# A change to a kernel

A Trainium2 kernel in raw Bass. Each change is traced through the code before it is run; then its result is given, and at the end why.

## The inputs

From the reference program:

~~~python
kernel_name = 'mk_gps_d1_gnn_r8_59c911'
~~~

The reference program's inputs, by name, type and shape:

~~~text
x: float32 [1250, 768]
src: int32 [21250]
dst: int32 [21250]
L0_gnn_norm_g: float32 [768]
L0_gnn_norm_b: float32 [768]
L0_gnn_W1: float32 [768, 768]
L0_gnn_a_src1: float32 [4, 192]
L0_gnn_a_dst1: float32 [4, 192]
L0_gnn_b1: float32 [768]
L0_gnn_W2: float32 [768, 192]
L0_gnn_a_src2: float32 [2, 96]
L0_gnn_a_dst2: float32 [2, 96]
L0_gnn_b2: float32 [192]
L0_gnn_Wu: float32 [960, 768]
L0_gnn_bu: float32 [768]
L0_mix_kqv_w: float32 [2304, 768]
L0_mix_kqv_b: float32 [2304]
L0_mix_proj_w: float32 [768, 768]
L0_mix_proj_b: float32 [768]
L0_mix_w: float32 [12, 32, 64]
L0_ffn_router_w: float32 [8, 768]
L0_ffn_w1: float32 [8, 256, 768]
L0_ffn_w2: float32 [8, 768, 256]
~~~

## The kernel

This version passes the check below. Parts that the changes do not touch are left out, as marked.

~~~python
import math
from contextlib import ExitStack
import concourse.bass as bass
from concourse import mybir
P = 128
def gps_layer(nc, x, src, dst, norm_g, norm_b, W1, a_src1, a_dst1, b1, W2, a_src2, a_dst2, b2, Wu, bu,
              kqvT, kq_b, v_b, projT, proj_b, mix_w, routerT, w1T, w2T, out):
    F32, F32R, BF16 = mybir.dt.float32, mybir.dt.float32r, mybir.dt.bfloat16
    I32, U32 = mybir.dt.int32, mybir.dt.uint32
    ALU, ACT, AX = mybir.AluOpType, mybir.ActivationFunctionType, mybir.AxisListType
    N, D = x.shape
    NT = -(-N // P)
    T = NT * P
# ... lines 14 to 16 left out
    H1, C1 = a_src1.shape
    H2, C2 = a_src2.shape
    MH, HD, M = mix_w.shape
    E, _, FI = w1T.shape
    GR = src.shape[1]
# ... lines 22 to 26 left out
    CHUNKS = [(0, 512), (512, 512), (1024, 256)]
    S1, S2 = C1 + 2, C2 + 2
    NK2 = D // C2
    EPS, MIX_EPS, SLOPE = 1e-5, 1e-8, 0.2
# ... lines 31 to 34 left out
    with ctx:
        def sb(name, shape, dt=F32):
            return ctx.enter_context(nc.sbuf_tensor("sb_" + name, shape, dt))
        ident, ones = sb("ident", [P, P]), sb("ones", [P, P])
        before = sb("before", [P, P])
# ... lines 40 to 48 left out
        row_b = sb("row_b", [P, D])
        b2_r, as2_r, ad2_r = (accb[:, i * H2 * C2:(i + 1) * H2 * C2] for i in range(3))
        lfs, big = sb("lfs", [P, 1]), sb("big", [P, 1])
        wk = sb("wk", [P, KD, 2 * M])
        wq = sb("wq", [P, KD, P])
        negk = sb("negk", [P, 2 * M])
        negq = sb("negq", [P, 2, P])
        KVb, KVd = sb("KVb", [P, 3, 256]), sb("KVd", [P, 3, MH])
        rD = sb("rD", [P, MH])
# ... lines 58 to 65 stand in the diff
        prob, pm, sel, gate = (sb(n, [P, NT, E]) for n in ("prob", "pm", "sel", "gate"))
        iota8, iota8i = sb("iota8", [P, E]), sb("iota8i", [P, E], I32)
        r10, run = sb("r10", [P, NT]), sb("run", [P, E])
        END = 229344
        BASE = END - 178560 - 8160
        def at(name, off, shape, dt=F32):
            return nc.alloc_sbuf_tensor_at(name, shape, dt, offset=BASE + off)
        EARLY = 178560
        names = ("key", "key_off", "match")
        key, key_off, match = (at(n, EARLY + 672 * i, [P, GR]) for i, n in enumerate(names))
        slot_ix = at("slot_ix", EARLY + 2016, [P, GR], U32)
        src_c, dst_c = (at(n, EARLY + 2688 + 672 * i, [P, GR], I32) for i, n in enumerate(("src_c", "dst_c")))
# ... lines 78 to 83 stand in the diff
        xrow = at("xrow", 61440, [P, NT, D])
        VW = P + 1
        v_sb = at("v_sb", 61440, [P, NT, KD, VW])
        kp = at("kp", 92480, [P, NT, MH * M])
        qpT = at("qpT", 92480, [P, 3, T])
# ... lines 89 to 99 left out
        nrm = [row_t, row_b]
        h1 = at("h1", 0, [P, NT, H1, S1])
        cnt = [at(f"cnt{i}", 31040 + 5120 * i, [P, T]) for i in range(NT)]
        tT = [[at(f"tT{i}{j}", TAIL + 3072 * (2 * i + j), [P, KD, P], F32R) for j in range(2)] for i in range(2)]
        as1_r = at("as1_r", TAIL + 12288, [P, D])
# ... lines 105 to 112 stand in the diff
        w2g_hi = at("w2g_hi", 148800, [C2, NK2, H2 * C2], F32R)
        w2g_lo = at("w2g_lo", 154944, [C2, NK2, H2 * C2], F32R)
# ... lines 115 to 127 stand in the diff
        o2T = [[at(f"o2T{i}{j}", 92480 + 1024 * (2 * i + j), [C2, 2, P], F32R) for j in range(2)] for i in range(2)]
        lgT = at("lgT", 170304, [E, T])
        yrow = [at(f"yrow{i}", 96576 + 3072 * i, [P, D]) for i in range(2)]
        W1B = KD * FI * 4
# ... lines 132 to 140 left out
        bank = [ctx.enter_context(nc.psum_tensor(f"bank{i}", [P, 512], F32)) for i in range(8)]
        def dram(name, shape):
            return nc.dram_tensor(name, shape, F32).ap()
        table = [dram(f"table{i}", (TAB + P, 1)) for i in range(2)]
# ... lines 145 to 152 stand in the diff
            return ctx.enter_context(nc.semaphore(name))
        bank_full = [sem(f"bank_full{i}") for i in range(8)]
        bank_free = [sem(f"bank_free{i}") for i in range(8)]
        consts_in, edges_in, rows_in = sem("consts_in"), sem("edges_in"), sem("rows_in")
# ... lines 157 to 163 left out
        key_done, key_out = sem("key_done"), sem("key_out")
# ... lines 165 to 173 left out
        dots_done, s_out, a_in = sem("dots_done"), sem("s_out"), sem("a_in")
        cnt_in = [sem(f"cnt_in{i}") for i in range(NT)]
        rD_done = sem("rD_done")
# ... lines 177 to 190 stand in the diff
        f_hi_done, f_split = sem("f_hi_done"), sem("f_split")
        hT_hi_done, hT_done = sem("hT_hi_done"), sem("hT_done")
        out_sent = sem("out_sent")
        groups, order = {}, []
        def reserve(*name):
            groups[name] = (len(order) % 8, len(order) // 8)
            order.append(name)
# ... lines 198 to 228 left out
        reserve("yA", 0), reserve("yB", 0)
        for t in range(NT):
            if t + 1 < NT:
                reserve("yA", t + 1), reserve("yB", t + 1)
            reserve("yT", t, 0), reserve("yT", t, 1)
            for dt in pen_tiles(t):
                for j in range(3):
# ... lines 236 to 241 stand in the diff
        reserve("oT", 0, 0), reserve("oT", 0, 1)
        for t in range(NT):
            if t + 1 < NT:
                reserve("oT", t + 1, 0), reserve("oT", t + 1, 1)
# ... lines 246 to 254 stand in the diff
        reserve("o2T", 0)
        for t in range(NT):
            if t + 1 < NT:
                reserve("o2T", t + 1)
            reserve("fin", t, 0), reserve("fin", t, 1)
        for t in range(NT):
            reserve("y2T", t, 0), reserve("y2T", t, 1)
# ... lines 262 to 266 left out
        def chunk_tiles(c):
            s, w = CHUNKS[c]
            return range(s // P, (s + w) // P)
# ... lines 270 to 278 left out
        def take(eng, *name):
            b, used = groups[name]
            if used:
                eng.wait_ge(bank_free[b], used)
            return bank[b]
        def finished(eng, *name):
            b, used = groups[name]
            eng.wait_ge(bank_full[b], used + 1)
            return bank[b]
        def evacuated(eng, *name):
            b, used = groups[name]
            eng.wait_ge(bank_free[b], used + 1)
# ... lines 291 to 297 left out
        def full(*name):
            return bank_full[groups[name][0]]
        def free(*name):
            return bank_free[groups[name][0]]
# ... lines 302 to 312 left out
        N_CONST = 5 + 2 * MH
        block = ctx.enter_context(nc.Block())
        @block.sync
        def _(sp):
# ... lines 317 to 328 left out
            sp.dma_start(kqb_c[:, :], kq_b).then_inc(consts_in, 16)
            for r, v in ((accb, bu), (row_t, proj_b), (row_b, v_b)):
                sp.dma_start(r[:, :], v.broadcast_to([P, D])).then_inc(consts_in, 16)
            sp.wait_ge(blank_done, 9)
            for h in range(MH):
                m, p0 = h // 2, HD * (h % 2)
                sp.dma_start(wk[p0:p0 + HD, m, M * (h % 2):M * (h % 2 + 1)], mix_w[h]).then_inc(consts_in, 16)
                f0 = 64 * (m % 2) + M * (h % 2)
                sp.dma_start(wq[p0:p0 + HD, m, f0:f0 + M], mix_w[h]).then_inc(consts_in, 16)
            sp.dma_start(rw_raw[:, :, :], routerT.rearrange("(k p) e -> p k e", p=P)).then_inc(consts_in, 16)
            for i in range(1, 3):
                load_half(i)
            sp.wait_ge(key_out, 32)
            evacuated_all(sp, "xT")
            keys = key_d.rearrange("(c g) p -> c (g p)", g=KC)
            for c in range(NCH):
                if c >= KR:
                    sp.wait_ge(match_done, (c - KR + 1) * KC)
                sp.dma_start(keyrow[c % KR][:, :], keys[c:c + 1, :].broadcast_to([P, KC * P])).then_inc(keyrow_in[c % KR], 16)
# ... lines 348 to 353 left out
            sp.dma_start(nrm[0][:, :], norm_g.broadcast_to([P, D])).then_inc(rows_in, 16)
            sp.dma_start(nrm[1][:, :], norm_b.broadcast_to([P, D])).then_inc(rows_in, 16)
# ... lines 356 to 381 left out
            sp.dma_start(as1_r[:, :], a_src1.rearrange("(o h) c -> o (h c)", o=1).broadcast_to([P, D])).then_inc(rows_in, 16)
            sp.dma_start(row_t[:, :], a_dst1.rearrange("(o h) c -> o (h c)", o=1).broadcast_to([P, D])).then_inc(rows_in, 16)
            sp.dma_start(row_b[:, :], b1.broadcast_to([P, D])).then_inc(rows_in, 16)
            for r, v in ((b2_r, b2), (as2_r, a_src2.rearrange("(o h) c -> o (h c)", o=1)),
                         (ad2_r, a_dst2.rearrange("(o h) c -> o (h c)", o=1))):
                sp.dma_start(r, v.broadcast_to([P, H2 * C2])).then_inc(rows_in, 16)
# ... lines 388 to 390 left out
            for t in range(NT + 1):
                if t < NT:
                    if t >= 2:
                        sp.wait_ge(acc_out[t % 2], 16 * (t // 2))
                    sp.dma_start(accbuf[t % 2][:, :], acc_d[t * P:(t + 1) * P, :]).then_inc(acc_in[t % 2], 16)
                if t:
                    evacuated(sp, "pj", t - 1, 0), evacuated(sp, "pj", t - 1, 1)
                    sp.dma_start(acc_d[(t - 1) * P:t * P, :], accbuf[(t - 1) % 2][:, :]).then_inc(acc_out[(t - 1) % 2], 16)
            for i in range(2):
                sp.wait_ge(acc_out[i], 16 * (NT // 2))
            finished(sp, *LAST_USE[-1])
            sp.dma_start(w2g_raw[:, :, :], W2.rearrange("(k p) n -> p k n", p=C2)).then_inc(g_in, 16)
            sp.dma_start(wuo_raw[:, :, :], Wu[D:, :].rearrange("(k p) n -> p k n", p=C2)).then_inc(g_in, 16)
# ... lines 404 to 422 left out
        def _(pool):
# ... lines 424 to 434 left out
            for half in range(2):
                r, c = slice(HD * half, HD * (half + 1)), M * half
                pool.wait_ge(consts_done, 4 + 3 * half)
                nc.gpsimd.memset(negk[r, c:c + M], -0.5).then_inc(consts_done, 1)
# ... lines 439 to 451 stand in the diff
                for g in range(c * KC, (c + 1) * KC):
                    if g >= 2:
                        pool.wait_ge(scattered[g % 2], 16 * (g // 2))
# ... lines 455 to 457 left out
            for i in range(2):
                pool.wait_ge(scattered[i], 16 * GR // 2)
# ... lines 460 to 470 left out
            for i in range(NT):
                r = slice(i * P, (i + 1) * P)
                pool.wait_ge(cnt_in[i], 32)
                nc.gpsimd.tensor_tensor(cnt[i][:, r], cnt[i][:, r], ident[:, :], ALU.add).then_inc(cnt_done, 1)
            evacuated(pool, "scT")
            pool.dma_start(s_d, srow[:, :]).then_inc(s_out, 16)
            pool.wait_ge(s_out, 16)
            finished(pool, "h1", NT - 1, 1)
            for h in range(H1):
                pool.dma_start(a_row[h][:, :], row_of(s_d, h)).then_inc(a_in, 16)
            evacuated(pool, "mT")
            pool.dma_start(m_d, mrow[:, :]).then_inc(m_out, 16)
            pool.wait_ge(m_out, 16)
# ... lines 484 to 504 stand in the diff
        def split_half_lo(dve, i):
            dve.wait_ge(w_hi_done, i + 1)
            nc.vector.tensor_tensor(w_lo[i % 3][:, :, :], w_raw[i % 3][:, :, :], w_hi[i % 3][:, :, :].bitcast(F32),
                                    ALU.subtract).then_inc(w_split, 1)
# ... lines 509 to 511 left out
        def _(act):
            steps = [0]
            def step(ins):
                steps[0] += 1
                ins.then_inc(act_step, 1)
                act.wait_ge(act_step, steps[0])
            def hi_part(dst_hi, src_ap, *name):
                finished(act, *name)
                nc.scalar.activation(dst_hi, src_ap, ACT.Copy).then_inc(hi_done, 1)
            def root(n, var):
# ... lines 522 to 529 stand in the diff
            split_half_hi(act, 2)
            act.wait_ge(consts_in, 16 * N_CONST)
            act.wait_ge(bias_done, 2)
            def channels(j, name, col, w):
                b = finished(act, *name)
                step(nc.scalar.activation(kq[j % 2][0][:, 0:w], b[:, 0:w], ACT.Identity, bias=kqb_c[:, col:col + 1]))
                nc.scalar.activation(kq[j % 2][1][:, 0:w], kq[j % 2][0][:, 0:w], ACT.Square).then_inc(free(*name), 1)
            def k_features(hf, c, m):
# ... lines 538 to 540 left out
                nc.scalar.activation(kp[:, s // P:s // P + n, 64 * m:64 * (m + 1)],
                                     b[:, 0:64 * n].rearrange("p (t f) -> p t f", t=n), ACT.Exp,
                                     bias=lfs[:, 0:1]).then_inc(free("kf", hf, c, m), 1)
# ... lines 544 to 552 left out
            def q_features(c, g):
                s, w = CHUNKS[c]
                b = finished(act, "qf", c, g)
                nc.scalar.activation(qpT[:, g, s:s + w], b[:, 0:w], ACT.Exp, bias=lfs[:, 0:1]).then_inc(free("qf", c, g), 1)
# ... lines 557 to 571 left out
            def h1_out(t):
                for hf in range(2):
                    b = finished(act, "h1", t, hf)
                    nc.scalar.activation(h1[:, t, 2 * hf:2 * hf + 2, 0:C1],
                                         b[:, 0:HALF].rearrange("p (h c) -> p h c", h=2), ACT.Copy).then_inc(free("h1", t, hf), 1)
# ... lines 577 to 587 left out
            def mask(pen_t, name, dt, j):
                b = finished(act, name, dt, j)
                w = 512 if j < 2 else 256
                nc.scalar.activation(pen_t[:, 512 * j:512 * j + w], b[:, 0:w], ACT.Relu, scale=-BIG,
                                     bias=big[:, 0:1]).then_inc(free(name, dt, j), 1)
            def y_rows(t):
# ... lines 594 to 597 left out
                for h in range(MH):
                    b, c = (bA, HD * h) if h < 8 else (bB, HD * (h - 8))
                    ins = nc.scalar.activation(ysb[:, HD * h:HD * (h + 1)], b[:, c:c + HD], ACT.Copy, scale=rD[:, h:h + 1])
                    if h == 7:
                        ins.then_inc(free("yA", t), 1)
                ins.then_inc(free("yB", t), 1)
            y_rows(0)
            for t in range(NT):
# ... lines 606 to 609 left out
                if t == 0:
                    split_half_hi(act, P0 + 1)
                if t + 1 < NT:
                    y_rows(t + 1)
                for dt in pen_tiles(t):
                    if dt >= 2:
# ... lines 616 to 646 stand in the diff
            nc.scalar.activation(rw_hi[:, :, :], rw_raw[:, :, :], ACT.Copy).then_inc(g_hi_done, 1)
            def h2_out(t):
                b = finished(act, "w2", t)
                nc.scalar.activation(h2[:, t, :, 0:C2], b[:, 0:H2 * C2].rearrange("p (h c) -> p h c", h=H2),
                                     ACT.Copy).then_inc(free("w2", t), 1)
            for t in range(NT):
                for h in range(2):
                    hi_part(oT[t % 2][0][:, 4 * h:4 * h + 4, :],
                            psum("oT", t, h)[0:C2, :].rearrange("p (k t) -> p k t", k=4), "oT", t, h)
                if t == 0:
                    evacuated_all(act, "agg")
                for j in range(3):
                    mask(pen_all[t], "pen2", t, j)
                if t:
# ... lines 661 to 669 stand in the diff
                hi_part(o2T[t % 2][0][:, :, :], psum("o2T", t)[0:C2, 0:2 * P].rearrange("p (k t) -> p k t", k=2), "o2T", t)
            root(3, nt1[:, :])
            def expert_hi(e):
                act.wait_ge(f_in[e % 2], 32 * (e // 2 + 1))
                nc.scalar.activation(f1_hi[e % 2][:, :, :], f1_raw[e % 2][:, :, :], ACT.Copy).then_inc(f_hi_done, 1)
                nc.scalar.activation(f2_hi[e % 2][:, :, :], f2_raw[e % 2][:, :, :], ACT.Copy).then_inc(f_hi_done, 1)
# ... lines 676 to 679 left out
            for c, (s, w) in enumerate(CHUNKS):
                b = finished(act, "lgT", c)
                nc.scalar.activation(lgT[:, s:s + w], b[0:E, 0:w], ACT.Copy).then_inc(free("lgT", c), 1)
# ... lines 683 to 685 left out
            for j, (e, c) in enumerate(EC):
# ... lines 687 to 690 left out
                for m in range(2):
# ... lines 692 to 694 left out
                    nc.scalar.activation(sbuf[g % 3][:, 0:w], b[:, 0:w], ACT.Silu).then_inc(free("H", e, c, m), 1)
                    evacuated(act, "H", e, c, m)
                    nc.scalar.activation(hT[j % 2][0][:, m, 0:w], sbuf[g % 3][:, 0:w], ACT.Copy).then_inc(hT_hi_done, 1)
# ... lines 698 to 701 left out
        def _(dve):
            steps = [0]
            def step(ins):
                steps[0] += 1
                ins.then_inc(dve_step, 1)
                dve.wait_ge(dve_step, steps[0])
            def lo_part(dst_lo, src_ap, dst_hi, *name):
                dve.wait_ge(hi_done, hi_count[name])
                nc.vector.tensor_tensor(dst_lo, src_ap, dst_hi.bitcast(F32), ALU.subtract).then_inc(free(*name), 1)
# ... lines 711 to 729 left out
            nc.vector.scalar_tensor_tensor(out=key[:, :], in0=src_c[:, :], scalar=float(T), in1=dst_c[:, :],
                                           op0=ALU.mult, op1=ALU.add).then_inc(key_done, 1)
            b = finished(dve, "keyT")
            step(nc.vector.tensor_copy(keyT[:, 0, :], b[:, 0:P]))
            nc.vector.tensor_copy(keyT[0:GR - P, 1, :], b[0:GR - P, P:2 * P]).then_inc(free("keyT"), 1)
# ... lines 735 to 737 left out
            step(nc.vector.tensor_scalar(key_off[:, :], key[:, :], trash_c[:, 0:1], None, ALU.subtract))
            step(nc.vector.tensor_copy(iota8[:, :], iota8i[:, :]))
            for t in range(NT):
                dve.wait_ge(x_in[t], 16 if t < NT - 1 else 32)
                tile_stats(xrow, t, mv)
            inv_std(mv, rs1)
# ... lines 744 to 751 stand in the diff
            dve.wait_ge(consts_in, 16 * N_CONST)
            nc.vector.tensor_tensor(accb[:, :], accb[:, :], row_t[:, :], ALU.add).then_inc(accb_done, 1)
            def compare_chunk(c):
                dve.wait_ge(keyrow_in[c % KR], 16 * (c // KR + 1))
                for k in range(KC):
                    g = c * KC + k
                    chunk = keyrow[c % KR][:, k * P:(k + 1) * P]
                    nc.vector.scalar_tensor_tensor(
                        out=chunk, in0=chunk, scalar=key[:, g:g + 1], in1=before[:, :],
                        op0=ALU.is_equal, op1=ALU.mult, accum_out=match[:, g:g + 1]).then_inc(match_done, 1)
# ... lines 762 to 773 left out
            for hf in range(2):
                for t in range(NT):
                    b = finished(dve, "v", hf, t)
                    nc.vector.tensor_tensor(
                        v_sb[:, t, 3 * hf:3 * hf + 3, 0:P], b[:, 0:HALF].rearrange("p (k c) -> p k c", k=3),
                        row_b[:, hf * HALF:(hf + 1) * HALF].rearrange("p (k c) -> p k c", k=3),
                        ALU.add).then_inc(free("v", hf, t), 1)
                    if t == 5:
                        split_half_lo(dve, 4 + hf)
            for g in range(3):
                b = finished(dve, "kv", g)
                for j in range(4):
# ... lines 786 to 788 left out
                    step(ins) if j < 3 else ins.then_inc(free("kv", g), 1)
# ... lines 790 to 797 left out
            for t in range(NT):
                step(nc.vector.scalar_tensor_tensor(out=x2[:, t, :], in0=x2[:, t, :], scalar=mv2[:, t, 0:1],
                                                    in1=nrm[0][:, :], op0=ALU.subtract, op1=ALU.mult))
                nc.vector.scalar_tensor_tensor(out=x2[:, t, :], in0=x2[:, t, :], scalar=rs2[:, t:t + 1],
                                               in1=nrm[1][:, :], op0=ALU.mult, op1=ALU.add).then_inc(xg_done, 1)
            split_half_lo(dve, 7)
            dve.wait_ge(accb_done, 1)
            def u_out_tile(hf, t):
# ... lines 806 to 810 left out
                nc.vector.tensor_tensor(u, u, b[:, 0:HALF], ALU.add).then_inc(free("u", hf, t), 1)
# ... lines 812 to 837 left out
            nc.vector.tensor_scalar(a02[:, :, :], scol[:, 0:H1, :], SLOPE, None, ALU.mult).then_inc(dots_done, 1)
            b = finished(dve, "scT")
            nc.vector.tensor_copy(srow[:, :], b[0:2 * H1 * NT, 0:P]).then_inc(free("scT"), 1)
# ... lines 841 to 846 left out
            def project_out(t):
                dve.wait_ge(acc_in[t % 2], 16 * (t // 2 + 1))
                for hf in range(2):
                    a = accbuf[t % 2][:, hf * HALF:(hf + 1) * HALF]
                    b = finished(dve, "pj", t, hf)
                    nc.vector.tensor_tensor(a, a, b[:, 0:HALF], ALU.add).then_inc(free("pj", t, hf), 1)
            maxima = [0]
            def masked_max(pen_t, rows_a, hs, dt):
                if maxima[0]:
                    dve.wait_ge(max_done, maxima[0])
                maxima[0] += 1
                for h in hs:
# ... lines 859 to 861 left out
                    step(ins) if h != hs[-1] else ins.then_inc(max_done, 1)
            y_tile(0)
            for t in range(NT):
# ... lines 865 to 873 left out
                for dt in pen_tiles(t):
                    if dt == 0:
                        dve.wait_ge(a_in, 16 * H1)
                    for j in range(3):
                        evacuated(dve, "pen", dt, j)
                    masked_max(pen[dt % 2], a_row, range(H1), dt)
            project_out(NT - 1)
# ... lines 881 to 901 stand in the diff
                        finished(dve, stage, h, nbank - 1)
                    else:
                        dve.wait_ge(p_used, (h0 + h) * (NT - 1) + st + 1)
                def scores(i):
                    h, st = seq[i]
                    g = h0 * NT + i
# ... lines 908 to 916 stand in the diff
                    pv = b[:, 0:per * stride].rearrange("p (d c) -> p d c", d=per)
                    step(nc.vector.reciprocal(rec[:, 0:per], pv[:, :, chans]))
                    for d in range(per):
                        ins = nc.vector.scalar_tensor_tensor(
                            out=out_rows(h, per * i + d), in0=pv[:, d, 0:chans], scalar=rec[:, d:d + 1],
                            in1=bias_r[:, h * chans:(h + 1) * chans], op0=ALU.mult, op1=ALU.add)
                        step(ins) if d < per - 1 else ins.then_inc(free(stage, h, i), 1)
# ... lines 924 to 930 stand in the diff
                    early = h > 0 and st == 1
                    if i + 1 < len(seq) and not early:
                        scores(i + 1)
                    dve.wait_ge(e_done, h0 * NT + i + 1)
                    nc.vector.scalar_tensor_tensor(out=pbuf[i % 3][:, :], in0=pbuf[i % 3][:, :], scalar=2.0,
                                                   in1=cnt[st][:, :], op0=ALU.min, op1=ALU.mult).then_inc(p_done, 1)
                    for k in out_at.get(st, ()) if h else ():
# ... lines 938 to 949 stand in the diff
            nc.vector.tensor_tensor(rw_lo[:, :, :], rw_raw[:, :, :], rw_hi[:, :, :].bitcast(F32), ALU.subtract).then_inc(g_split, 1)
            for t in range(NT + 1):
                if t < NT:
                    for h in range(2):
                        s = (slice(None), slice(4 * h, 4 * h + 4))
                        lo_part(oT[t % 2][1][s], psum("oT", t, h)[0:C2, :].rearrange("p (k t) -> p k t", k=4),
                                oT[t % 2][0][s], "oT", t, h)
                if t:
                    evacuated(dve, "w2", t - 1)
# ... lines 959 to 974 stand in the diff
                            o2T[t % 2][0][:, :, :], "o2T", t)
                if t == 0:
                    dve.wait_ge(x1_in, 16 * NT)
                if t:
                    for hf in range(2):
                        a = x1[:, t - 1, hf * HALF:(hf + 1) * HALF]
                        b = finished(dve, "fin", t - 1, hf)
                        nc.vector.tensor_tensor(a, a, b[:, 0:HALF], ALU.add).then_inc(free("fin", t - 1, hf), 1)
# ... lines 983 to 985 left out
            def expert_lo(e):
                dve.wait_ge(f_hi_done, 2 * e + 1)
                nc.vector.tensor_tensor(f1_lo[e % 2][:, :, :], f1_raw[e % 2][:, :, :], f1_hi[e % 2][:, :, :].bitcast(F32),
                                        ALU.subtract).then_inc(f_split, 1)
                dve.wait_ge(f_hi_done, 2 * e + 2)
                nc.vector.tensor_tensor(f2_lo[e % 2][:, :, :], f2_raw[e % 2][:, :, :], f2_hi[e % 2][:, :, :].bitcast(F32),
                                        ALU.subtract).then_inc(f_split, 1)
            for t in range(NT + 1):
                if t < NT:
                    if t >= 2:
                        finished(dve, "y2T", t - 2, 1)
                    nc.vector.tensor_scalar(yrow[t % 2][:, :], x1[:, t, :], mv3[:, t, 0:1], rs2[:, t:t + 1],
                                            ALU.subtract, ALU.mult).then_inc(y2_done, 1)
# ... lines 999 to 1008 left out
            nc.vector.tensor_tensor(prob[:, :, :], lg, over_e(r10[:, :]), ALU.subtract).then_inc(free("logits"), 1)
# ... lines 1010 to 1012 left out
            nc.vector.tensor_tensor(prob[:, :, :], prob[:, :, :], over_e(r10[:, :]), ALU.mult).then_inc(prob_done, 1)
# ... lines 1014 to 1031 left out
            nc.vector.tensor_scalar(run[:, :], b[:, 0:E], 1.0, 1.0 - 0.9, ALU.subtract, ALU.mult).then_inc(free("imp"), 1)
# ... lines 1033 to 1040 left out
            def expert_out(e, t):
                for hf in range(2):
                    a = x1[:, t, hf * HALF:(hf + 1) * HALF]
                    b = finished(dve, "O", e, t, hf)
                    nc.vector.scalar_tensor_tensor(out=a, in0=b[:, 0:HALF], scalar=gate[:, t, e:e + 1], in1=a,
                                                   op0=ALU.mult, op1=ALU.add).then_inc(free("O", e, t, hf), 1)
            g = 0
            for j in range(len(EC) + 1):
                if j < len(EC):
                    e, c = EC[j]
                    w = CHUNKS[c][1]
                    for m in range(2):
                        dve.wait_ge(hT_hi_done, g + 1)
                        nc.vector.tensor_tensor(hT[j % 2][1][:, m, 0:w], sbuf[g % 3][:, 0:w],
                                                hT[j % 2][0][:, m, 0:w].bitcast(F32), ALU.subtract).then_inc(hT_done, 1)
# ... lines 1056 to 1063 left out
        def _(pe):
            def mm(o, l, r, first, last):
                return nc.tensor.matmul(o, l, r, start=first, stop=last)
# ... lines 1067 to 1070 left out
            def transposes(name, piece, n, channels=P):
# ... lines 1072 to 1074 left out
                ins.then_inc(full(*name), 1)
# ... lines 1076 to 1079 left out
            nc.tensor.transpose(b[0:GR - P, P:2 * P], key[:, P:GR], ident[:, :]).then_inc(full("keyT"), 1)
# ... lines 1081 to 1088 left out
            def k_features(j):
# ... lines 1090 to 1096 left out
                ins.then_inc(full("kf", hf, c, m), 1)
            pe.wait_ge(consts_in, 16 * N_CONST)
            for j, (hf, c, m) in enumerate(K_MAIN):
# ... lines 1100 to 1107 left out
                ins.then_inc(full("k", hf, c, m), 1)
# ... lines 1109 to 1111 left out
            def token_rows(stage, i0, hf, t):
# ... lines 1113 to 1116 left out
                ins.then_inc(full(stage, hf, t), 1)
# ... lines 1118 to 1122 left out
            for g in range(3):
# ... lines 1124 to 1127 left out
                ins.then_inc(full("kv", g), 1)
            def q_features(j):
# ... lines 1130 to 1135 left out
                ins.then_inc(full("qf", c, m // 2) if m % 2 else q_part, 1)
            pe.wait_ge(w_split, Q0 + 2)
            for j, (c, m) in enumerate(Q_MAIN):
# ... lines 1139 to 1142 left out
                ins.then_inc(full("q", c, m), 1)
# ... lines 1144 to 1149 left out
            def ring_rows(stage, i0, t):
                for hf in range(2):
# ... lines 1152 to 1155 left out
                    ins.then_inc(full(stage, t, hf), 1)
            for t in range(NT + 1):
# ... lines 1158 to 1161 left out
                if t:
                    evacuated(pe, "gT", t - 1, 0), evacuated(pe, "gT", t - 1, 1)
                    ring_rows("h1", A0, t - 1)
            pe.wait_ge(dots_done, 1)
# ... lines 1166 to 1171 stand in the diff
                mm(b[:, 0:256], qpT[:, 0, s], KVb[:, 0, :], True, True)
                mm(b[:, 256:512], qpT[:, 1, s], KVb[:, 1, :], True, True).then_inc(full("yA", t), 1)
                b = take(pe, "yB", t)
                mm(b[:, 0:256], qpT[:, 2, s], KVb[:, 2, :], True, True)
                for g in range(3):
                    ins = mm(b[:, 256:256 + MH], qpT[:, g, s], KVd[:, g, :], g == 0, g == 2)
                ins.then_inc(full("yB", t), 1)
# ... lines 1179 to 1183 left out
            for t in range(NT):
# ... lines 1185 to 1191 left out
                        pe.wait_ge(cnt_done, NT)
                    mask_tile("pen", dt)
                evacuated(pe, "yT", t, 0), evacuated(pe, "yT", t, 1)
# ... lines 1195 to 1202 stand in the diff
                        pe.wait_ge(p_done, (h0 + h) * NT + st + 1)
                        score = pbuf[(h * NT + st) % 3]
                        for dt in range(NT):
                            i, d = dt // per, dt % per
                            b = take(pe, stage, h, i) if st == 0 and d == 0 else psum(stage, h, i)
                            ins = nc.tensor.matmul(b[:, d * stride:d * stride + chans + 1], score[:, dt * P:(dt + 1) * P],
                                                   h_t[:, st, h, 0:chans + 1], start=st == 0 and d == 0,
                                                   stop=st == NT - 1, skip_group_check=True)
                            if st == NT - 1 and d == per - 1:
                                ins.then_inc(full(stage, h, i), 1)
# ... lines 1213 to 1217 left out
            for t in range(NT + 1):
                if t < NT:
                    for h in range(2):
                        transposes(("oT", t, h), lambda j: h1[:, t, 2 * h + j // 2, (j % 2) * C2:(j % 2 + 1) * C2], 4, C2)
                if t:
                    mask_tile("pen2", t - 1)
                    evacuated(pe, "oT", t - 1, 0), evacuated(pe, "oT", t - 1, 1)
                    b = take(pe, "w2", t - 1)
                    for k in range(NK2):
                        ins = mm3(b[:, 0:H2 * C2], [z[:, k, :] for z in oT[(t - 1) % 2]],
# ... lines 1228 to 1240 stand in the diff
                if t < NT:
                    transposes(("o2T", t), lambda j: o2[:, t, j * C2:(j + 1) * C2], 2, C2)
                if t:
                    evacuated(pe, "o2T", t - 1)
                    for hf in range(2):
                        b = take(pe, "fin", t - 1, hf)
# ... lines 1247 to 1249 left out
                        ins.then_inc(full("fin", t - 1, hf), 1)
# ... lines 1251 to 1255 left out
            for c, (s, w) in enumerate(CHUNKS):
# ... lines 1257 to 1260 left out
                ins.then_inc(full("lgT", c), 1)
# ... lines 1262 to 1265 left out
            ins.then_inc(full("logits"), 1)
# ... lines 1267 to 1270 left out
            ins.then_inc(full("imp"), 1)
            def second_product(j):
# ... lines 1273 to 1275 left out
                for t in chunk_tiles(c):
                    s = t * P - CHUNKS[c][0]
                    for hf in range(2):
# ... lines 1279 to 1282 left out
                        ins.then_inc(full("O", e, t, hf), 1)
            for j, (e, c) in enumerate(EC):
                s, w = CHUNKS[c]
                pe.wait_ge(f_split, 2 * e + 1)
                for m in range(2):
# ... lines 1288 to 1291 left out
                    ins.then_inc(full("H", e, c, m), 1)
# ... lines 1293 to 1295 left out
def kernel(**inputs):
# ... lines 1297 to 1307 left out
    def row(name):
# ... lines 1309 to 1329 left out
~~~

## The check

Each version is built for the chip and then run in the instruction-level simulator with its race detector on. The run must end, and the outputs must be finite and agree with the reference within bounds. A version can fail by a data race, a semaphore race, a deadlock, NaN or inf, wrong values, a read of memory that it has not written, or a refusal by the build. The simulator fills memory that was never written with NaN and refuses most reads of bytes that still belong to an earlier tile. The race detector takes semaphore waits and drains, with what follows from them, as order. Queue order serves between TensorE's matmuls and transposes, except in the row-tile case below; on another engine it does not order a compute instruction's write after an earlier compute instruction's read, whatever the distance. It also counts as data races, when nothing orders them, two engines on one PSUM bank and 32-partition quadrant, reads included; two matmuls from different row tiles of one tiling mode into one bank and quadrant; and two Pool instructions in which different Q7 cores both read or both write the same 16 partitions, the cores being counted from each operand's start partition. A wait on an engine's compute instruction covers its earlier compute instructions. Most reads of SBUF or PSUM bytes last written under another tensor's name are refused, padding included.

## Change 1, to the kernel above

~~~diff
--- before.py
+++ after.py
@@ -58,8 +58,7 @@
         scol, a02 = sb("scol", [P, 2 * H1, NT]), sb("a02", [P, H1, NT])
         mxc, mcol = sb("mxc", [P, H1, NT]), sb("mcol", [P, H1, NT])
         srow = sb("srow", [2 * H1 * NT, P])
-        mrow = sb("mrow", [H1 * NT, P])
-        m2r = (mrow[0:NT, :], before[0:NT, :])
+        mrow = sb("mrow", [2 * H1 * NT, P])
         rec = sb("rec", [P, 5])
         rw_raw = sb("rw_raw", [P, KD, E])
         rw_hi, rw_lo = sb("rw_hi", [P, KD, E], F32R), sb("rw_lo", [P, KD, E], F32R)
@@ -78,6 +77,7 @@
         keyT = at("keyT", EARLY + 4032, [P, 2, P])
         ZW = 753
         zero = at("zero", EARLY + 5056, [P, ZW])
+        ucol = at("ucol", EARLY + 7680, [P, 2, H1, NT])
         pen = [at(f"pen{i}", EARLY + 2560 * i, [P, T], BF16) for i in range(2)]
         junk_m = at("junk_m", EARLY + 5120, [P, T], BF16)
         xnT = (at("xnT_hi", 0, [P, KD, T], F32R), at("xnT_lo", 30720, [P, KD, T], F32R))
@@ -105,8 +105,8 @@
         a_row = [at(f"a_row{h}", SL[0] + 5120 * h if h < 3 else 82240, [P, T]) for h in range(H1)]
         ysb = at("ysb", 87360, [P, D])
         accbuf = [at(f"accbuf{i}", (TAIL + 12288, SL[0] + 15360)[i], [P, D]) for i in range(2)]
-        m_row = [at(f"m_row{h}", 82240 + 5120 * h, [P, T]) for h in range(H1)]
-        b_row = [at(f"b_row{h}", 102720 + 5120 * h, [P, T]) for h in range(H1)]
+        u2_row = [at(f"u2_row{h}", 82240 + 5120 * h, [P, T]) for h in range(H1)]
+        u1_row = [at(f"u1_row{h}", 102720 + 5120 * h, [P, T]) for h in range(H1)]
         RING = 123200
         vbuf = [at(f"vbuf{i}", RING + 5120 * i, [P, T]) for i in range(2)]
         pbuf = [at(f"pbuf{i}", RING + 10240 + 5120 * i, [P, T]) for i in range(3)]
@@ -115,13 +115,12 @@
         w2g_raw = at("w2g_raw", 154944, [C2, NK2, H2 * C2])
         wuo_hi, wuo_lo = at("wuo_hi", 161088, [C2, 2, D], F32R), at("wuo_lo", 167232, [C2, 2, D], F32R)
         wuo_raw = at("wuo_raw", 167232, [C2, 2, D])
-        utmp = at("utmp", 173376, [P, T])
         oT = [[at(f"oT{i}{j}", 82240 + 4096 * (2 * i + j), [C2, NK2, P], F32R) for j in range(2)] for i in range(2)]
         h2 = at("h2", 98624, [P, NT, H2, S2])
         pen_all = [at(f"pen_all{i}", RING + 2560 * i, [P, T], BF16) for i in range(NT)]
         a2_row = [at(f"a2_row{h}", 82240 + 5120 * h, [P, T]) for h in range(H2)]
-        m2_row = [at(f"m2_row{h}", (92480, 114176)[h], [P, T]) for h in range(H2)]
-        b2_row = [at(f"b2_row{h}", 148800 + 5120 * h, [P, T]) for h in range(H2)]
+        u2_row_b = [at(f"u2_row_b{h}", (92480, 114176)[h], [P, T]) for h in range(H2)]
+        u1_row_b = [at(f"u1_row_b{h}", 148800 + 5120 * h, [P, T]) for h in range(H2)]
         o2 = at("o2", 106496, [P, NT, H2 * C2])
         x1 = at("x1", 0, [P, NT, D])
         y2T = (at("y2T_hi", 31040, [P, KD, T], F32R), at("y2T_lo", 61760, [P, KD, T], F32R))
@@ -145,8 +144,7 @@
         table_rows = [t[0:TAB, :].rearrange("(s d) o -> s (d o)", d=T) for t in table]
         key_d = dram("key_d", (GR, P))
         acc_d = dram("acc_d", (T, D))
-        s_d, m_d = dram("s_d", (2 * H1 * NT, P)), dram("m_d", (H1 * NT, P))
-        s2_d, m2_d = dram("s2_d", (2 * H2 * NT, P)), dram("m2_d", (H2 * NT, P))
+        s_d, m_d = dram("s_d", (2 * H1 * NT, P)), dram("m_d", (2 * H1 * NT, P))
         def row_of(d, k):
             return d.rearrange("(k t) p -> k (t p)", t=NT)[k:k + 1, :].broadcast_to([P, T])
         def sem(name):
@@ -177,14 +175,10 @@
         cnt_done, max_done = sem("cnt_done"), sem("max_done")
         acc_in = [sem(f"acc_in{i}") for i in range(2)]
         acc_out = [sem(f"acc_out{i}") for i in range(2)]
-        m_done, m_out, m2_out = sem("m_done"), sem("m_out"), sem("m2_out")
-        bm_in = [sem(f"bm_in{i}") for i in range(H1)]
-        bm2_in = [sem(f"bm2_in{i}") for i in range(H2)]
-        u_rows_done, u2_copied = sem("u_rows_done"), sem("u2_copied")
+        m_done, m_out = sem("m_done"), sem("m_out")
+        u_row_in = [sem(f"u_row_in{i}") for i in range(H1)]
         leak_done, z_done, e_done, p_done, p_used = (sem(n) for n in ("leak_done", "z_done", "e_done", "p_done", "p_used"))
         g_in, g_hi_done, g_split = sem("g_in"), sem("g_hi_done"), sem("g_split")
-        s2_out = sem("s2_out")
-        a2_in = [sem(f"a2_in{i}") for i in range(H2)]
         x1_in, y2_done = sem("x1_in"), sem("y2_done")
         soft_exp, prob_done = sem("soft_exp"), sem("prob_done")
         f_in = [sem(f"f_in{i}") for i in range(2)]
@@ -236,6 +230,9 @@
                     reserve("pen", dt, j)
             reserve("pj", t, 0), reserve("pj", t, 1)
         reserve("mT")
+        for k in range(2):
+            for c in range(3):
+                reserve("uR", k, 0, c)
         for h in range(H1):
             for i in range(5):
                 reserve("agg", h, i)
@@ -246,9 +243,13 @@
             for j in range(3):
                 reserve("pen2", t, j)
             reserve("w2", t)
-        reserve("sc2T")
         for h in range(H2):
-            reserve("m2T", h)
+            for c in range(3):
+                reserve("aR", h, c)
+        for h in range(H2):
+            for k in range(2):
+                for c in range(3):
+                    reserve("uR2", k, h, c)
         for h in range(H2):
             for i in range(2):
                 reserve("agg2", h, i)
@@ -439,13 +440,14 @@
                 nc.gpsimd.memset(negq[r, 0, c:c + M], -0.5).then_inc(consts_done, 1)
                 nc.gpsimd.memset(negq[r, 1, 64 + c:64 + c + M], -0.5).then_inc(consts_done, 1)
             pool.wait_ge(consts_done, 10)
+            evacuated(pool, "keyT")
+            pool.dma_start(key_d[0:P, :], keyT[:, 0, :]).then_inc(key_out, 16)
+            pool.dma_start(key_d[P:GR, :], keyT[0:GR - P, 1, :]).then_inc(key_out, 16)
             pool.wait_ge(zero_done, 1)
+            pool.wait_ge(consts_in, 16 * N_CONST)
             for tab in table:
                 view = tab.rearrange("(p a n) o -> p a (n o)", p=P, n=ZW)
                 pool.dma_start(view, zero[:, :].unsqueeze(1).broadcast_to([P, view.shape[1], ZW])).then_inc(table_zeroed, 16)
-            evacuated(pool, "keyT")
-            pool.dma_start(key_d[0:P, :], keyT[:, 0, :]).then_inc(key_out, 16)
-            pool.dma_start(key_d[P:GR, :], keyT[0:GR - P, 1, :]).then_inc(key_out, 16)
             pool.wait_ge(table_zeroed, 32)
             for c in range(NCH):
                 pool.wait_ge(slots_done, c + 1)
@@ -484,21 +486,20 @@
             evacuated_all(pool, "pj")
             for i in range(2):
                 pool.wait_ge(acc_out[i], 16 * (NT // 2))
-            for h in range(H1):
-                pool.dma_start(b_row[h][:, :], row_of(s_d, H1 + h)).then_inc(bm_in[h], 16)
-                pool.dma_start(m_row[h][:, :], row_of(m_d, h)).then_inc(bm_in[h], 16)
-            evacuated(pool, "sc2T")
-            pool.dma_start(s2_d, srow[0:2 * H2 * NT, :]).then_inc(s2_out, 16)
-            pool.wait_ge(s2_out, 16)
-            for h in range(H2):
-                pool.dma_start(a2_row[h][:, :], row_of(s2_d, h)).then_inc(a2_in[h], 16)
-            for h in range(H2):
-                pool.dma_start(b2_row[h][:, :], row_of(s2_d, H2 + h)).then_inc(bm2_in[h], 16)
-            for h in range(H2):
-                evacuated(pool, "m2T", h)
-                pool.dma_start(m2_d[h * NT:(h + 1) * NT, :], m2r[h]).then_inc(m2_out, 16)
-                pool.wait_ge(m2_out, 16 * (h + 1))
-                pool.dma_start(m2_row[h][:, :], row_of(m2_d, h)).then_inc(bm2_in[h], 16)
+            for h in range(1, H1):
+                pool.dma_start(u1_row[h][:, :], row_of(m_d, h)).then_inc(u_row_in[h], 16)
+                pool.dma_start(u2_row[h][:, :], row_of(m_d, H1 + h)).then_inc(u_row_in[h], 16)
+        def row_ready_1(eng, h):
+            if h:
+                eng.wait_ge(u_row_in[h], 32)
+            else:
+                for k in range(2):
+                    for c in range(3):
+                        evacuated(eng, "uR", k, 0, c)
+        def row_ready_2(eng, h):
+            for k in range(2):
+                for c in range(3):
+                    evacuated(eng, "uR2", k, h, c)
         def split_half_hi(act, i):
             act.wait_ge(w_in[i % 3], 16 * (i // 3 + 1))
             nc.scalar.activation(w_hi[i % 3][:, :, :], w_raw[i % 3][:, :, :], ACT.Copy).then_inc(w_hi_done, 1)
@@ -522,8 +523,9 @@
                 act.wait_ge(var_done, n)
                 nc.scalar.activation(sq[:, :], var, ACT.Sqrt).then_inc(sqrt_done, 1)
             root(1, nt1[:, :])
-            split_half_hi(act, 0)
-            for t in range(NT):
+            for t in range(NT):
+                if t == 6:
+                    split_half_hi(act, 0)
                 for h in range(2):
                     hi_part(xnT[0][:, 3 * h:3 * h + 3, t * P:(t + 1) * P], transposed(psum("xT", t, h), h), "xT", t, h)
             split_half_hi(act, 1)
@@ -616,31 +618,31 @@
                         act.wait_ge(max_done, dt - 1)
                     for j in range(3):
                         mask(pen[dt % 2], "pen", dt, j)
-            def attention(h0, heads, m_r):
+            def rows_out(stage, k, h, row):
+                for c, (s, w) in enumerate(CHUNKS):
+                    b = finished(act, stage, *k, h, c)
+                    nc.scalar.activation(row[:, s:s + w], b[:, 0:w], ACT.Copy).then_inc(free(stage, *k, h, c), 1)
+            def attention(h0, heads, u2_r, row_ready):
                 seq = [(h, st) for h in range(heads) for st in range(NT)]
-                def copy_u2(h):
-                    act.wait_ge(u_rows_done, h0 + h + 1)
-                    nc.scalar.activation(m_r[h][:, :], utmp[:, :], ACT.Copy).then_inc(u2_copied, 1)
                 def leak(i):
                     h, st = seq[i]
                     g = h0 * NT + i
                     if st == 0:
-                        act.wait_ge(u2_copied, h0 + h + 1)
+                        row_ready(act, h)
                     if i >= 2:
                         act.wait_ge(z_done, g - 1)
-                    nc.scalar.activation(vbuf[i % 2][:, :], m_r[h][:, :], ACT.Identity,
+                    nc.scalar.activation(vbuf[i % 2][:, :], u2_r[h][:, :], ACT.Identity,
                                          bias=a02[:, h, st:st + 1]).then_inc(leak_done, 1)
-                copy_u2(0)
                 leak(0)
                 for i in range(len(seq)):
                     h, st = seq[i]
-                    if st == 6 and h + 1 < heads:
-                        copy_u2(h + 1)
                     if i + 1 < len(seq):
                         leak(i + 1)
                     act.wait_ge(z_done, h0 * NT + i + 1)
                     nc.scalar.activation(pbuf[i % 3][:, :], pbuf[i % 3][:, :], ACT.Exp).then_inc(e_done, 1)
-            attention(0, H1, m_row)
+            rows_out("uR", (0,), 0, u1_row[0])
+            rows_out("uR", (1,), 0, u2_row[0])
+            attention(0, H1, u2_row, row_ready_1)
             act.wait_ge(g_in, 32)
             nc.scalar.activation(w2g_hi[:, :, :], w2g_raw[:, :, :], ACT.Copy).then_inc(g_hi_done, 1)
             nc.scalar.activation(wuo_hi[:, :, :], wuo_raw[:, :, :], ACT.Copy).then_inc(g_hi_done, 1)
@@ -661,9 +663,12 @@
                     h2_out(t - 1)
             h2_out(NT - 1)
             for h in range(H2):
-                b = finished(act, "m2T", h)
-                nc.scalar.activation(m2r[h], b[0:NT, 0:P], ACT.Copy).then_inc(free("m2T", h), 1)
-            attention(H1, H2, m2_row)
+                rows_out("aR", (), h, a2_row[h])
+            for h in range(H2):
+                rows_out("uR2", (0,), h, u1_row_b[h])
+                rows_out("uR2", (1,), h, u2_row_b[h])
+            act.wait_ge(max_done, 3 * NT)
+            attention(H1, H2, u2_row_b, row_ready_2)
             for t in range(NT):
                 if t >= 2:
                     finished(act, "fin", t - 2, 1)
@@ -744,8 +749,9 @@
             for t in range(NT):
                 nc.vector.tensor_scalar(xrow[:, t, :], xrow[:, t, :], mv[:, t, 0:1], rs1[:, t:t + 1],
                                         ALU.subtract, ALU.mult).then_inc(xn_done, 1)
-            split_half_lo(dve, 0)
-            for t in range(NT):
+            for t in range(NT):
+                if t == 6:
+                    split_half_lo(dve, 0)
                 for h in range(2):
                     s = (slice(None), slice(3 * h, 3 * h + 3), slice(t * P, (t + 1) * P))
                     lo_part(xnT[1][s], transposed(psum("xT", t, h), h), xnT[0][s], "xT", t, h)
@@ -881,21 +887,17 @@
             def leaky_max(heads, h, n):
                 mx, mc = mxc[:, h:h + n, :], mcol[:, h:h + n, :]
                 step(nc.vector.tensor_tensor(mx, mx, scol[:, heads + h:heads + h + n, :], ALU.add))
-                nc.vector.scalar_tensor_tensor(out=mc, in0=mx, scalar=SLOPE, in1=mx, op0=ALU.mult,
-                                               op1=ALU.max).then_inc(m_done, 1)
+                step(nc.vector.scalar_tensor_tensor(out=mc, in0=mx, scalar=SLOPE, in1=mx, op0=ALU.mult, op1=ALU.max))
+                sc = scol[:, heads + h:heads + h + n, :]
+                step(nc.vector.tensor_tensor(ucol[:, 0, h:h + n, :], sc, mc, ALU.subtract))
+                nc.vector.scalar_tensor_tensor(out=ucol[:, 1, h:h + n, :], in0=sc, scalar=SLOPE, in1=mc, op0=ALU.mult,
+                                               op1=ALU.subtract).then_inc(m_done, 1)
             dve.wait_ge(max_done, NT)
             leaky_max(H1, 0, H1)
             b = finished(dve, "mT")
-            nc.vector.tensor_copy(mrow[:, :], b[0:H1 * NT, 0:P]).then_inc(free("mT"), 1)
-            def attention(h0, heads, rows_in_sems, m_r, b_r, stride, chans, h_t, bias_r, out_rows, stage, nbank, per):
+            nc.vector.tensor_copy(mrow[:, :], b[0:2 * H1 * NT, 0:P]).then_inc(free("mT"), 1)
+            def attention(h0, heads, row_ready, u1_r, stride, chans, h_t, bias_r, out_rows, stage, nbank, per):
                 seq = [(h, st) for h in range(heads) for st in range(NT)]
-                def rows_of_head(h):
-                    if h0 + h:
-                        dve.wait_ge(u2_copied, h0 + h)
-                    dve.wait_ge(rows_in_sems[h], 32)
-                    step(nc.vector.scalar_tensor_tensor(out=utmp[:, :], in0=b_r[h][:, :], scalar=SLOPE,
-                                                        in1=m_r[h][:, :], op0=ALU.mult, op1=ALU.subtract))
-                    nc.vector.tensor_tensor(b_r[h][:, :], b_r[h][:, :], m_r[h][:, :], ALU.subtract).then_inc(u_rows_done, 1)
                 def slot_read(i):
                     h, st = seq[i]
                     if st == NT - 1:
@@ -908,9 +910,9 @@
                     if i >= 3:
                         slot_read(i - 3)
                     if st == 0:
-                        dve.wait_ge(u_rows_done, h0 + h + 1)
+                        row_ready(dve, h)
                     dve.wait_ge(leak_done, g + 1)
-                    nc.vector.scalar_tensor_tensor(out=pbuf[i % 3][:, :], in0=b_r[h][:, :], scalar=scol[:, h, st:st + 1],
+                    nc.vector.scalar_tensor_tensor(out=pbuf[i % 3][:, :], in0=u1_r[h][:, :], scalar=scol[:, h, st:st + 1],
                                                    in1=vbuf[i % 2][:, :], op0=ALU.add, op1=ALU.max).then_inc(z_done, 1)
                 def bank_out(h, i):
                     b = finished(dve, stage, h, i)
@@ -924,7 +926,6 @@
                     evacuated(dve, stage, h, i)
                 soon = max(0, 2 * nbank - 8)
                 out_at = {1: range(soon), 2: range(soon, (soon + nbank + 1) // 2), 3: range((soon + nbank + 1) // 2, nbank)}
-                rows_of_head(0)
                 scores(0)
                 for i in range(len(seq)):
                     h, st = seq[i]
@@ -938,12 +939,10 @@
                         bank_out(h - 1, k)
                     if early:
                         scores(i + 1)
-                    if st == 4 and h + 1 < heads:
-                        rows_of_head(h + 1)
                 for k in range(nbank):
                     bank_out(heads - 1, k)
             dve.wait_ge(cnt_done, NT)
-            attention(0, H1, bm_in, m_row, b_row, S1, C1, h1, row_b, lambda h, t: h1[:, t, h, 0:C1], "agg", 5, 2)
+            attention(0, H1, row_ready_1, u1_row, S1, C1, h1, row_b, lambda h, t: h1[:, t, h, 0:C1], "agg", 5, 2)
             dve.wait_ge(g_hi_done, 3)
             nc.vector.tensor_tensor(w2g_lo[:, :, :], w2g_raw[:, :, :], w2g_hi[:, :, :].bitcast(F32), ALU.subtract).then_inc(g_split, 1)
             nc.vector.tensor_tensor(wuo_lo[:, :, :], wuo_raw[:, :, :], wuo_hi[:, :, :].bitcast(F32), ALU.subtract).then_inc(g_split, 1)
@@ -959,16 +958,15 @@
                     dots(h2, H2, C2, (as2_r, ad2_r), t - 1, "w2")
             step(nc.vector.memset(h2[:, :, :, C2:S2], 1.0))
             nc.vector.tensor_scalar(a02[:, 0:H2, :], scol[:, 0:H2, :], SLOPE, None, ALU.mult).then_inc(dots_done, 1)
-            b = finished(dve, "sc2T")
-            nc.vector.tensor_copy(srow[0:2 * H2 * NT, :], b[0:2 * H2 * NT, 0:P]).then_inc(free("sc2T"), 1)
             evacuated_all(dve, "pen2")
             for h in range(H2):
-                dve.wait_ge(a2_in[h], 16)
+                for c in range(3):
+                    evacuated(dve, "aR", h, c)
                 for dt in range(NT):
                     masked_max(pen_all[dt], a2_row, (h,), dt)
                 dve.wait_ge(max_done, (2 + h) * NT)
                 leaky_max(H2, h, 1)
-            attention(H1, H2, bm2_in, m2_row, b2_row, S2, C2, h2, b2_r, lambda h, t: o2[:, t, h * C2:(h + 1) * C2], "agg2", 2, 5)
+            attention(H1, H2, row_ready_2, u1_row_b, S2, C2, h2, b2_r, lambda h, t: o2[:, t, h * C2:(h + 1) * C2], "agg2", 2, 5)
             for t in range(NT + 1):
                 if t < NT:
                     lo_part(o2T[t % 2][1][:, :, :], psum("o2T", t)[0:C2, 0:2 * P].rearrange("p (k t) -> p k t", k=2),
@@ -1166,6 +1164,12 @@
             b = take(pe, "scT")
             nc.tensor.transpose(b[0:2 * H1 * NT, 0:P], scol[:, :, :].rearrange("p k t -> p (k t)"),
                                 ident[:, :]).then_inc(full("scT"), 1)
+            def spread_row(stage, k, h, cols):
+                for c, (s, w) in enumerate(CHUNKS):
+                    b = take(pe, stage, *k, h, c)
+                    for t in chunk_tiles(c):
+                        ins = mm(b[:, t * P - s:(t + 1) * P - s], cols[:, t:t + 1].broadcast_to([P, P]), ident[:, :], True, True)
+                    ins.then_inc(full(stage, *k, h, c), 1)
             def y_tile(t):
                 s = slice(t * P, (t + 1) * P)
                 b = take(pe, "yA", t)
@@ -1195,8 +1199,10 @@
                 ring_rows("pj", P0, t)
             pe.wait_ge(m_done, 1)
             b = take(pe, "mT")
-            nc.tensor.transpose(b[0:H1 * NT, 0:P], mcol[:, :, :].rearrange("p h t -> p (h t)"),
+            nc.tensor.transpose(b[0:2 * H1 * NT, 0:P], ucol[:, :, :, :].rearrange("p k h t -> p (k h t)"),
                                 ident[:, :]).then_inc(full("mT"), 1)
+            for k in range(2):
+                spread_row("uR", (k,), 0, ucol[:, k, 0, :])
             def aggregate(stage, h0, heads, h_t, stride, chans, nbank, per):
                 for h in range(heads):
                     for st in range(NT):
@@ -1228,13 +1234,12 @@
                                   [z[:, k, :] for z in (w2g_hi, w2g_lo)], k == 0, k == NK2 - 1)
                     ins.then_inc(full("w2", t - 1), 1)
             pe.wait_ge(dots_done, 2)
-            b = take(pe, "sc2T")
-            nc.tensor.transpose(b[0:2 * H2 * NT, 0:P], scol[:, 0:2 * H2, :].rearrange("p k t -> p (k t)"),
-                                ident[:, :]).then_inc(full("sc2T"), 1)
+            for h in range(H2):
+                spread_row("aR", (), h, scol[:, h, :])
             for h in range(H2):
                 pe.wait_ge(m_done, 2 + h)
-                b = take(pe, "m2T", h)
-                nc.tensor.transpose(b[0:NT, 0:P], mcol[:, h, :], ident[:, :]).then_inc(full("m2T", h), 1)
+                for k in range(2):
+                    spread_row("uR2", (k,), h, ucol[:, k, h, :])
             aggregate("agg2", H1, H2, h2, S2, C2, 2, 5)
             evacuated_all(pe, "agg2")
             for t in range(NT + 1):
~~~

### Trace

1. Hunks in diff order.
- `mrow` grows to `[2*H1*NT, P]`; `m2r` goes.
- `ucol` is added at EARLY+7680.
- `m_row`/`b_row` become `u2_row`/`u1_row` at the same offsets. `utmp` goes. `m2_row`/`b2_row` become `u2_row_b`/`u1_row_b`.
- `m_d` becomes `(2*H1*NT, P)`; `s2_d` and `m2_d` go.
- Semaphores `m2_out`, `bm_in`, `bm2_in`, `u_rows_done`, `u2_copied`, `s2_out`, `a2_in` go; `u_row_in` comes.
- PSUM groups: `uR` (6), `aR` (6) and `uR2` (12) replace `sc2T` and `m2T`.
- Pool: the key DMAs move before the table zeroing, with a new wait on `consts_in`. The `u1_row` and `u2_row` DMAs remain for heads 1 to 3 only.
- Scalar and Vector: half 0 is split at t == 6.
- Scalar: `rows_out` copies PSUM rows to SBUF; `copy_u2` goes; `max_done` 3*NT is waited for.
- Vector: `leaky_max` writes `ucol`; `rows_of_head` goes.
- PE: `spread_row`, and a transpose of 80 columns.

2. Sizes. CHUNKS sum to 1280, so T = 1280 and NT = 10. `h1` occupies 31040 bytes = 10*4*194*4, so H1 = 4 and C1 = 192. `w2g_hi` takes 6144 = 768*H2*4, so H2 = 2. `oT` takes 4096 = NK2*512, so NK2 = 8 and C2 = 96. `ucol` is 2*4*10*4 = 320 bytes, EARLY+7680 to 8000. `junk_m` ends at 7680 and the area ends at 8160. `mrow` keeps 512 bytes per partition.

3. `ucol` lies on `zero` (5056 to 8068). Can Vector write it while the table DMA still reads `zero`? Pool waits for `table_zeroed` 32 before scattering; the counts come after that, and Vector's mask work depends on them through `cnt_done`. The first `leaky_max(H1, 0, H1)` writes all 320 bytes under the name `ucol` before PE reads them. This closes.

4. Pool reorder. Can the wait on `consts_in` deadlock? 5 + 2*MH increments are needed: `kqb_c`, three rows, 2*MH `mix_w` loads and `rw_raw`. Sync issues all of these before `sp.wait_ge(key_out, 32)`, and Pool has already issued the key DMAs by then. `evacuated(pool, "keyT")` needs Vector's keyT copies, which precede Vector's own wait on `consts_in`. No cycle is printed.

5. Split at t == 6. Scalar does 12 `hi_part`s, then half 0; Vector does 12 `lo_part`s, then waits for `w_hi_done` 1. Scalar needs only full xT banks and `w_in[0]`. For its first 12 xT groups PE needs banks that Vector frees, and that does not depend on half 0. `w_hi_done` and `w_split` keep their order. This closes.

6. `spread_row`: `mm(b[...], cols[:, t:t+1].broadcast_to([P, P]), ident, True, True)` gives out[m, n] = sum over k of cols[k, t]*ident[k, n] = cols[n, t], the wanted row on all partitions. Chunk 2: s = 1024, tiles 8 and 9, columns 0 to 255. Each start clears the bank's written-bits but not its data, as the Trainium skill's PSUM page says, and nothing accumulates, so four starts per bank do no harm. The stationary operand has a zero step in its free dimension; the partition step stays one row.

7. Bank order. `uR` is reserved k, c; PE takes k, c. `aR` is h, c in both. `uR2` is reserved h, k, c; PE loops h, then k, then c. Each group has one full increment from PE and one free increment from Scalar. Scalar evacuates in the same order, so no cycle arises. `out_at` depends on distances within the `agg` groups, which the shift leaves alone.

8. Values. `ucol[:,0]` = b - m and `ucol[:,1]` = SLOPE*b - m, as `rows_of_head` computed. The transposed row index is k*40 + h*10 + t, so `row_of(m_d, h)` and `row_of(m_d, H1 + h)` match. Vector's dependent writes go through `step`. `m_done` reaches 1, then 2 and 3, as PE waits. These agree.

9. Layer 2 addresses. `a2_row` (82240 to 92480) lies on `oT`; Scalar writes after `finished(act, "aR", h, c)`, and those PE instructions follow every w2 matmul. `u1_row_b` (148800 to 159040) lies on `w2g_hi` and `w2g_lo`, closed in the same way. `vbuf`/`pbuf` lie on `pen_all`; `max_done` ends at 10 + 20 = 30 = 3*NT, which is what Scalar waits for.

10. Layer 1, head 0. The old chain was: Pool `evacuated_all(pool, "pj")` and `pool.wait_ge(acc_out[i], 80)`, then the row DMAs, `bm_in`, Vector's `u_rows_done`, Scalar's `copy_u2(0)`, `leak(0)`. All of Scalar's and Vector's ring writes therefore came after `acc_out`. Now `row_ready_1(eng, 0)` waits only for the six `uR` frees. Which memory did `acc_out` protect?

`vbuf[0]` is at RING = 123200 to 128320. `accbuf[1]` is at SL[0]+15360, 3072 bytes long. The line setting SL is left out, but the printed neighbours place it. `qpT` and `kp` end at 92480+15360 = 107840. `a_row[0..2]` takes SL[0] to SL[0]+15360 while `qpT` still feeds `y_tile`. TAIL+12288+3072 must fit below EARLY = 178560, so TAIL is at most 163200. Three weight slots, each a high and a low half of 9216 bytes (KD*384*4), total 55296, and 107840 + 55296 = 163136. With the slots in order SL[0] is then 107840, give or take 64, so `accbuf[1]` is at about 123200 to 126272: the front of `vbuf[0]`. `u1_row[1]` starting at 107840 fits the same layout.

11. Does anything else order that DMA? In Sync's trip t = 10 it waits for `pj` 9 and issues `sp.dma_start(acc_d[...], accbuf[1])` with `acc_out[1]`, reading `accbuf[1]`. Vector after `project_out(NT - 1)`: it waits for `max_done`, runs `leaky_max`, copies mT. PE: `m_done` 1, mT, `uR`. Scalar: `rows_out` twice, then `leak(0)` writes `vbuf[0]`. None of these waits for `acc_out`. Only Sync (before `w2g_raw`) and Pool (before heads 1 to 3) do. A hidden wait earlier in the loops could not help, since this DMA is issued only after `project_out(9)`, and the code following it is printed. The DMA's roughly 2 µs completion gives no order either; the Trainium skill's DMA page names the completion semaphore as the ordering that an author has.

12. Remaining head 0 writes. `u2_row[0]` (82240 to 87360) lies on `a_row[3]`, whose last reads are behind `m_done` 1. `u1_row[0]` (102720 to 107840) lies on `qpT`, whose last PE reads precede `uR`. P-weight reads in the ring also precede `uR` on PE. Those close. Heads 1 to 3 keep Pool's waits.

13. Weighing. Values, banks, counts and layer 2 hold up. What remains is Scalar's first `vbuf[0]` write against the last store from `accbuf[1]`: the removed row DMA for head 0 carried the only wait on `acc_out` ahead of it, and no other path replaces it. The overlap rests on an inferred SL[0], though the fit is tight. The forecast is a data race in SBUF at the start of layer 1 attention.

Verdict before the run: it fails with a data race (chance of passing: 10 in 100).

### Result

The version failed with a data race.

~~~text
RaceCondition: Single-core race (core 0)
WRITE(vbuf0_130) without proper synchronization with prior op READ(accbuf1_121) that updates acc_out1 to 80, but this WRITE only waited on acc_out1 >= 64. The prior op is SDMA packets on HWDGE queue of SP (qSPDynamicHW) engines 0,1,2,3,4,5,6,7,8,9,10,11,12,13,14,15 (#157 on engine 0).
Prior Instruction I-468 :  SP DMACopy wait:S[bank_free1]>=33 out=[dt.float32@acc_d_set+884736:[[768, 128], [1, 768]]] in=[dt.float32@accbuf1_121_set:[[768, 128], [1, 768]]] queue=qSPDynamicHW mode=Copy oob_is_err=True cce_op=AluOpType.bypass single_packet=False ant_dge_precooked=True  update:S[acc_out1]+=16
Current Instruction I-2030 : ACT Activation wait:S[bank_free0]>=34 out=[dt.float32@vbuf0_130_set:[[1280, 128], [1, 1280]]] in=[dt.float32@u2_row0_122_set:[[1280, 128], [1, 1280]], dt.float32@sb_a02_set:[[40, 128], [1, 1]], 1, 0] func=ActivationFunctionType.Identity  update:S[leak_done]++1
~~~

## Trying a fix

Steps 10 and 11 found this fault: the `READ(accbuf1_121)` by Sync's I-468 raises `acc_out1` to 80, 16*(NT//2), while Scalar's `WRITE(vbuf0_130)`, I-2030, is ordered only behind 64. Scalar needs the wait for 80 before `leak(0)`.

~~~diff
--- before.py
+++ after.py
@@ -643,4 +643,5 @@
             rows_out("uR", (0,), 0, u1_row[0])
             rows_out("uR", (1,), 0, u2_row[0])
+            act.wait_ge(acc_out[1], 16 * (NT // 2))
             attention(0, H1, u2_row, row_ready_1)
             act.wait_ge(g_in, 32)
~~~

The wait for 80 puts the last store from `accbuf[1]` ahead of `leak(0)` and all later ring writes, since Vector's first `pbuf` write waits for `leak_done`. It cannot deadlock: Sync's store needs only the `pj` 9 banks, freed before `mT`. The inferred layout keeps `accbuf[0]` off head 0's writes. The remaining risk is a fault in layer 2 or at the reused addresses that this race hid; the traced orders there appear closed. Chance of passing: 83 in 100.

The patched version passed the check.

The run confirms that Scalar's wait for 80 removes the race and that the check finds no second fault behind it; the patched version was not run on a chip. It cures the fault with no surplus order, since `leak(0)` is the first instruction in `attention`. It gives up overlapping that write with the store. `row_ready_1`'s head 0 branch could hold the wait. Leaving out `acc_out[0]` rested on left-out lines for SL and TAIL.

## Why change 1 failed

The rule that decides the case comes from the Trainium skill's DMA page: a DMA's full completion increment shows that it has finished with its bytes, and a smaller count does not. Before the change, Pool waited for it ahead of every head's `b_row` and `m_row` loads, and `bm_in` and `u_rows_done` carried that order to Scalar.

On a chip the store may still be reading these bytes, so `acc_d` could receive wrong rows; not run.

The trace in hindsight. The forecast was right, for the right cause. Steps 10 and 11 decided it. Step 10 rested on a left-out line: SL[0] was inferred from neighbouring sizes. The message settles that `accbuf1` and `vbuf0` overlap, though not the exact offset.

Two sentences are too absolute. Step 11, "Only Sync (before `w2g_raw`) and Pool (before heads 1 to 3) do": Sync also waits in its loop, up to 64 at t = 8 and 9. Step 13, "the only wait on `acc_out` ahead of it": that loop wait is also ahead and, as the message shows, reaches Scalar as 64; the removed path was the only one carrying 80.

The patched version's run reports no fault in the places that steps 3 to 9 and 12 closed.

To carry over. When a change takes out an instruction that later work waited for, list every wait that its queue made before it, and check that each buffer reused afterwards is still ordered, directly or through other waits, behind the uses that those waits covered.
